# A change to a kernel

A Trainium2 kernel in raw Bass. Each change is traced through the code before it is run; then its result is given, and at the end why.

## The inputs

From the reference program:

~~~python
kernel_name = 'mk_macaron_d1_jaxref_r4_378d84'
~~~

The reference program's inputs, by name, type and shape:

~~~text
L0_attn_x: float32 [4, 1024, 256]
L0_attn_log_dt: float32 [256]
L0_attn_log_A_real: float32 [256, 32]
L0_attn_A_imag: float32 [256, 32]
L0_attn_C_real: float32 [256, 32]
L0_attn_C_imag: float32 [256, 32]
L0_attn_W: float32 [256, 256]
L0_attn_b: float32 [256]
L0_ffn_w1_w: float32 [1024, 256]
L0_ffn_w1_s: float32 [1024]
L0_ffn_w2_w: float32 [1024, 256]
L0_ffn_w2_s: float32 [1024]
L0_ffn_h1_w: float32 [1024, 1024]
L0_ffn_h1_s: float32 [1024]
L0_ffn_h2_w: float32 [1024, 1024]
L0_ffn_h2_s: float32 [1024]
L0_ffn_w3_w: float32 [256, 1024]
L0_ffn_w3_s: float32 [256]
~~~

## The kernel

This version passes the check below. Parts that the changes do not touch are left out, as marked.

~~~python
from contextlib import ExitStack
import concourse.bass as bass
import numpy as np
from concourse import mybir
ALU = mybir.AluOpType
ACT = mybir.ActivationFunctionType
F32 = mybir.dt.float32
F32R = mybir.dt.float32r
I32 = mybir.dt.int32
AX_X = mybir.AxisListType.X
P = 128
B, L, D, N2, HID = 4, 1024, 256, 32, 1024
TOK = L // 2
TILES = 2 * B
ALL = 2 * TILES
J = TOK // P
KD = D // P
KH = HID // P
# ... lines 19 to 34 stand in the diff
AHEAD = 4
PER_U = 3 * KH
ACT_SLOTS = 3
# ... lines 38 to 47 stand in the diff
def shape_constants():
    i = np.arange(P)
    two = np.pi * np.outer(2 * i + 1, i) / 256
# ... lines 51 to 53 left out
    tables = np.stack([c2, s2, c2.T, s2.T, np.cos(four), np.sin(four)], 1)
# ... lines 55 to 57 left out
    ci = c.copy()
    ci[0, 0] = 0.0
    cd, sd = c[:, 0].copy(), s[:, 0].copy()
    cd[0], sd[0] = 0.0, 0.5 / L
    s = s * np.array([-1.0 if b in NEG else 1.0 for b in FREQ])
    is_re = ((i % 64) < 32).astype(float)
# ... lines 64 to 78 stand in the diff
    return T * KH + m + 1
# ... lines 80 to 84 left out
    return (T - 4) // 2 if T in (6, 8, 10, 12) else None
# ... lines 86 to 95 stand in the diff
        return 11, 12
    if second_of(T):
# ... lines 98 to 115 stand in the diff
        for k in range(PER_U):
            if k == norm2_at(T)[0]:
                calls.append(("second", T - 1))
# ... lines 119 to 122 left out
def build(nc, a, out):
    ctx = ExitStack()
    with ctx:
        def sem(name):
            return ctx.enter_context(nc.semaphore(name))
        def scratch(name, shape):
            return nc.dram_tensor(name, shape, F32, kind="Internal").ap()
        x1_d, x2_d = scratch("x1_d", (TILES * TOK, D)), scratch("x2_d", (TILES * TOK, D))
# ... lines 131 to 136 stand in the diff
        size = lambda shape: 4 * int(np.prod(shape[1:]))
        def zone(start, *tensors):
            made = []
            for name, shape, *dt in tensors:
                made.append(nc.alloc_sbuf_tensor_at(name, shape, dt[0] if dt else F32, offset=base + start))
                start += (size(shape) + 31) // 32 * 32
            assert start <= arena_bytes - 32, (start, arena_bytes)
            return (*made, start)
# ... lines 145 to 147 left out
        raws, _ = zone(0, ("raws", [P, WEIGHTS]))
        assert _ == W0
        scales, s3, ident, flip, small, single, flag, expo, stats, mv, vare, rstd, X0 = zone(
# ... lines 151 to 155 left out
        hid_a_hi, hid_a_lo, hid_b_hi, hid_b_lo, xin, act_o, gz, Z0 = zone(
# ... lines 157 to 159 left out
        HB = X0 + 2 * 4 * KH * TOK
        zf, low, _ = zone(HB, ("zf", [P, KD, TOK]), ("low", [P, CHUNK], I32))
# ... lines 162 to 164 left out
        zb, wb, fb, tt, ks, tables, _ = zone(
            Z0, ("zb", [P, 8, D]), ("wb", [P, 8, D]), ("fb", [P, 8, D]), ("tt", [P, 4, D]),
            ("ks", [P, 2, 4, D]), ("tables", [P, 6, P]))
        TAB0 = Z0 + 4 * D * (8 + 8 + 8 + 4 + 8)
# ... lines 169 to 184 stand in the diff
        s_placed, s_raw_d, s_raw, s_scales, s_ahead = (sem(n) for n in (
# ... lines 186 to 195 stand in the diff
            "s_zt", "s_zhi", "s_zlo", "s_u", "s_act", "s_gate", "s_ghi", "s_glo", "s_hi", "s_split", "s_o", "s_upd",
            "s_x"))
        s_zb, s_dv, s_r4, s_rb, s_ef, s_cpe, s_xe, s_ei, s_sce, s_uvp = (sem(n) for n in (
            "s_zb", "s_dv", "s_r4", "s_rb", "s_ef", "s_cpe", "s_xe", "s_ei", "s_sce", "s_uvp"))
        s_of, s_cpo, s_ab, s_oi, s_sco, s_inv, s_yt, s_tr, s_g, s_pj, s_x2, s_x2st = (sem(n) for n in (
            "s_of", "s_cpo", "s_ab", "s_oi", "s_sco", "s_inv", "s_yt", "s_tr", "s_g", "s_pj", "s_x2", "s_x2st"))
        s_prod, s_pre, s_preo, s_wt, s_xc, s_bias = (sem(n) for n in (
            "s_prod", "s_pre", "s_preo", "s_wt", "s_xc", "s_bias"))
        s_mir, s_l1k, s_turn, s_kfin = (sem(n) for n in ("s_mir", "s_l1k", "s_turn", "s_kfin"))
# ... lines 205 to 207 left out
        def bank(i, n=1):
            return ps[:, i:i + n, :].rearrange("p a b -> p (a b)")
# ... lines 210 to 215 left out
        def place(c):
            at = c * CHUNK
            for t in (w1, w2, h1, h2, w3):
                flat = t[:, :, :].rearrange("p k n -> p (k n)")
                n = flat.shape[1]
# ... lines 221 to 228 stand in the diff
                for c in range(first, last):
                    sp.dma_start(raws[:, chunk(c)], a["weights"][:, chunk(c)]).then_inc(s_w[c], 16)
            sp.dma_start(gz[:, :, :], rows(a["x"], 0)).then_inc(s_xg, 16)
            sp.dma_start(ident[:, :], a["ident"]).then_inc(s_ident, 16)
            sp.dma_start(scales[:, :, :], a["scales"]).then_inc(s_scales, 16)
            load_weights(0, 2)
            sp.dma_start(s3[:, :], a["w3_s"]).then_inc(s_const, 16)
# ... lines 236 to 244 stand in the diff
                sp.dma_start(w_d, a["weights"]).then_inc(s_raw_d, 16)
# ... lines 246 to 248 left out
                at = 0
                for t in (w1, w2, h1, h2, w3):
                    flat = t[:, :, :].rearrange("p k n -> p (k n)")
                    sp.dma_start(flat.bitcast(F32), w_d[:, at:at + flat.shape[1]]).then_inc(s_raw, 16)
# ... lines 253 to 285 left out
            def load_batch(c):
# ... lines 287 to 291 left out
                for g in range(2):
                    sp.dma_start(zb[:, g * J:(g + 1) * J], rows(z2_d, 2 * (c - 1) + g)).then_inc(s_zb, 16)
            def store_batch(c):
# ... lines 295 to 300 stand in the diff
                    store_batch(second_of(T - 1))
                if T:
                    store_x(T - 1)
                if T == 5:
# ... lines 305 to 312 stand in the diff
                    load_residual(T)
# ... lines 314 to 319 left out
                elif second:
# ... lines 321 to 324 left out
                    sp.wait_ge(s_inv, second)
                    sp.dma_start(wt, a["proj"]).then_inc(s_wt, 16)
                    sp.dma_start(bias, a["bias"]).then_inc(s_wt, 16)
                    sp.wait_ge(s_yt, second)
                    for g in range(2):
                        sp.dma_start(wb[:, g * J:(g + 1) * J], rows(x1_d, 2 * (second - 1) + g)).then_inc(s_xc, 16)
                    if T <= TILES:
                        load_residual(T)
                    if second < B:
# ... lines 334 to 339 stand in the diff
        def _(pool):
            G = nc.gpsimd
            G.memset(ones[:, :], 1.0)
            G.memset(expo[:, :], -0.5).then_inc(s_one, 1)
            pool.wait_ge(s_one, 1)
            def inverse_root(which, tile):
                n = NORMS[which, tile]
                pool.wait_ge(s_stat, n + 1)
                G.tensor_tensor(rstd[:, :], vare[:, :], expo[:, :], ALU.pow).then_inc(s_rstd, 1)
            def norms(T):
                if norm2_at(T)[0] >= 0:
# ... lines 351 to 433 stand in the diff
                    inverse_root("first", T + 1)
                    pool.wait_ge(s_xc, 32 * second)
                    pool.wait_ge(s_wt, 32 * second)
                    for g in range(2):
                        half = wb[:, g * J:(g + 1) * J]
# ... lines 439 to 449 left out
        def _(act):
            A = nc.scalar.activation
            def hidden(T, k, func, scale):
# ... lines 453 to 461 left out
                A(act_o[:, k % ACT_SLOTS], bank(source), func, scale=scale).then_inc(s_act, 1)
            def load_table(func):
                A(warm[:, :], scales[:, 0, 0:1], func)
            def gated_high(T, m):
                act.wait_ge(s_gate, at_gate(T, m))
                A(hid_a_hi[:, m], gated[:, m % 2], ACT.Copy).then_inc(s_ghi, 1)
            def z_high(T):
# ... lines 469 to 501 stand in the diff
            def copy_odd(c):
                act.wait_ge(s_of, c + 1)
                A(tt[:, 0:2], units(5), ACT.Copy)
                A(tt[:, 2:4], units(6), ACT.Copy).then_inc(s_cpo, 1)
# ... lines 506 to 523 left out
            def finish_taps(i):
                act.wait_ge(s_turn, i + 1)
                if i:
                    A(ks[:, i % 2, 0], ks[:, i % 2, 3], ACT.Copy)
# ... lines 528 to 538 stand in the diff
                    if k == 19:
                        copy_odd(0)
                    for i, after in enumerate((16, 16, 18, 19, 23, 23)):
# ... lines 542 to 558 left out
            for T in range(ALL):
# ... lines 560 to 567 left out
# ... lines 568 to 578 stand in the diff
# ... lines 579 to 585 left out
        def _(dve):
            V = nc.vector
            steps = [0]
            def step(ins):
                ins.then_inc(s_step, 1)
                steps[0] += 1
                dve.wait_ge(s_step, steps[0])
            dv = [0]
            def mark(ins):
                ins.then_inc(s_dv, 1)
                dv[0] += 1
            def marked():
# ... lines 598 to 696 stand in the diff
# ... lines 697 to 710 left out
            def norms(T, k):
                if k == norm2_at(T)[0]:
                    norm_begin(xin, "second", T - 1)
                if k == norm2_at(T)[1]:
                    dve.wait_ge(s_xst, 16 * T)
                    norm_end(xin, "second", T - 1, s_z2)
                if k == norm1_at(T)[0] and T + 1 < ALL:
                    dve.wait_ge(s_xg, 16 * (T + 2))
# ... lines 719 to 753 stand in the diff
# ... lines 754 to 763 left out
            def fold_again():
                marked()
                pairs = wb[:, :, :].rearrange("p (t h j) d -> p t h (j d)", t=2, h=2)
                half = lambda i: zb[:, 4 * i:4 * i + 4].rearrange("p (t j) d -> p t (j d)", t=2)
# ... lines 768 to 1026 left out
            for T in range(ALL):
# ... lines 1028 to 1038 left out
                if T == 0:
# ... lines 1040 to 1043 left out
                    V.tensor_copy(flag[0:1, :], ps[0:1, 4, 0:1]).then_inc(s_flag, 1)
# ... lines 1045 to 1051 stand in the diff
                    z_low(T + 1)
# ... lines 1053 to 1069 left out
        def _(pe):
# ... lines 1071 to 1078 left out
            def product(o, weight, cols, act_, n, dt, after=None):
                for k in range(n):
                    if after:
                        after(k)
                    for i, part in enumerate(act_):
                        last = MM(o, weight[:, k, cols].bitcast(dt), part[:, k].bitcast(dt),
                                  start=(k == 0 and i == 0), stop=(k == n - 1 and i == len(act_) - 1))
                return last
# ... lines 1087 to 1127 left out
            def hidden_end(k, done):
                weight, cols, (hi, lo) = of_hidden(k)
                MM(bank(k % 4), weight[:, KH - 1, cols], lo[:, KH - 1], start=False, stop=True).then_inc(done, 1)
            def layer_three(T, dt):
                pe.wait_ge(s_act, at_u(T, PER_U - 1))
                for j in range(J):
                    o = ps[:, 2 + j // 2, (j % 2) * D:(j % 2 + 1) * D]
                    for k in range(KH):
                        if j == 0:
                            pe.wait_ge(s_split, at_split(T, 2 * KH + k))
                        for i, part in enumerate((hid_a_hi, hid_a_lo)):
# ... lines 1139 to 1161 stand in the diff
            def quarters(o, sine, cosine, x, done):
                MM(ps[:, o, 0:D], tables[:, sine], x[0], start=True, stop=True)
# ... lines 1164 to 1232 left out
            def feed_forward(dt, made):
                for T in range(ALL):
# ... lines 1235 to 1237 left out
                            layer_one(T, m, dt)
# ... lines 1239 to 1245 stand in the diff
                        pe.wait_ge(s_act, at_u(T, PER_U - 3))
# ... lines 1247 to 1275 left out
def spectrum_at(i):
# ... lines 1277 to 1283 stand in the diff
    import concourse.bacc as _bacc
# ... lines 1285 to 1312 left out
~~~

## The check

Each version is built for the chip and then run in the instruction-level simulator with its race detector on. The run must end, and the outputs must be finite and agree with the reference within bounds. A version can fail by a data race, a semaphore race, a deadlock, NaN or inf, wrong values, a read of memory that it has not written, or a refusal by the build. The simulator fills memory that was never written with NaN and refuses most reads of bytes that still belong to an earlier tile.

## Change 1, to the kernel above

~~~diff
--- before.py
+++ after.py
@@ -19,16 +19,16 @@
 EPS = 1e-5
 MAGIC = 1.5 * 2.0 ** 23
 TWO_PI_DOWN = float(np.nextafter(np.float32(2 * np.pi), np.float32(0)))
+PI_DOWN = TWO_PI_DOWN / 2
 INV_TWO_PI = float(1 / (2 * np.pi))
 LOG2E, LN2_HI, LN2_LO = 1.4426950408889634, 0.693359375, -2.12194440e-4
 A8 = L // P
-CH = 8
-SUBS = P // CH
-HALFP = P // 2
-DBL = 7
-SEEDS = DBL + 3
+SEEDS = 10
 EXPS = SEEDS // 2
-KPAR = 2 * A8 + 1 + DBL
+NV, NU = 8, 4
+PIECE = 16
+PIECES = P // PIECE
+SPAN = NU * NV
 CHUNK = 2048
 WEIGHTS = (2 * KD + 2 * KH) * HID + KH * D
 N_CHUNKS = WEIGHTS // CHUNK
@@ -38,10 +38,9 @@
 FREQ = (0, 4, 2, 6, 1, 5, 3, 7)
 NEG = (3, 6, 7)
 C_C, C_S, C_NCI, C_CD, C_SD = 0, 8, 16, 24, 25
-C_PH = 26
-C_MRE, C_MIM = 27, 29
-C_C4, C_S4, C_CA, C_SA = 31, 32, 33, 35
-N_SMALL = 37
+C_M, C_N, C_H, C_RE, C_IM, C_NRE = 26, 27, 28, 30, 31, 32
+C_C4, C_S4, C_CA, C_SA = 33, 34, 35, 37
+N_SMALL = 39
 def groups():
     i = np.arange(P)
     return [i, 255 - i, 511 - i, 256 + i, 1023 - i, 768 + i, 512 + i, 767 - i]
@@ -64,15 +63,11 @@
     half = i // 64
     quarter = np.pi * (2 * i + 1) / 1024
     eighth = [np.pi * (2 * n + 1) / 2048 for n in (i, 255 - i)]
-    cols = [c, s, -ci, cd[:, None], sd[:, None], 0.25 * is_re[:, None],
-            np.stack([2.0 * is_re * (half == h) for h in (0, 1)], 1),
-            np.stack([-2.0 * (1 - is_re) * (half == h) for h in (0, 1)], 1),
+    cols = [c, s, -ci, cd[:, None], sd[:, None],
+            np.stack([2.0 * is_re, -2.0 * (1 - is_re), half == 0, half == 1, is_re, 1 - is_re, -is_re], 1),
             np.cos(quarter)[:, None], np.sin(quarter)[:, None],
             np.stack([np.cos(e) for e in eighth], 1), np.stack([np.sin(e) for e in eighth], 1)]
-    return {"tables": tables, "small": np.concatenate(cols, 1), "taps": np.broadcast_to(np.arange(P), (P, P)),
-            "taps8": np.broadcast_to(P * np.arange(A8), (P, A8)), "ident": np.eye(P), "flip": np.eye(P)[::-1]}
-def seed_at(k):
-    return k // 2 + EXPS * (k % 2)
+    return {"tables": tables, "small": np.concatenate(cols, 1), "ident": np.eye(P), "flip": np.eye(P)[::-1]}
 def at_u(T, k):
     return T * PER_U + k + 1
 def at_gate(T, m):
@@ -86,10 +81,10 @@
 def norm1_at(T):
     if T == 0:
         return 13, 14
-    if T == 1:
-        return 13, 15
-    if T in (2, 3):
-        return 15, 17
+    if T in (1, 2):
+        return 13, 14
+    if T == 3:
+        return 17, 18
     if T == 4:
         return 19, 20
     if first_of(T):
@@ -98,18 +93,18 @@
         return 13, 14
     return 12, 13
 def norm2_at(T):
-    if T == 1:
+    if T in (1, 2):
         return 11, 12
-    if T in (2, 3):
-        return 11, 13
+    if T == 3:
+        return 12, 13
     if T == 4:
         return 18, 19
     if first_of(T):
         return (19, 20) if T <= TILES else (-1, -1)
     return (20, 21) if 4 < T <= TILES else (-1, -1)
-def turned_at(T):
-    return {1: {20: 0, 22: 1}, 2: {8 + 2 * i: 2 + i for i in range(8)},
-            3: {8 + 2 * i: 10 + i for i in range(6)}}.get(T, {})
+MADE = {(2, 17): 0, (2, 19): 1, (2, 21): 2, (3, 8): 3, (3, 9): 4, (3, 10): 5, (3, 11): 6, (3, 14): 7}
+MASKED = {(2, 18): 0, (2, 20): 1, (2, 22): 2, (3, 9): 3, (3, 10): 4, (3, 11): 5, (3, 12): 6, (3, 15): 7}
+MULTIPLIED = {(2, 20): 0, (2, 22): 1, (3, 8): 2, (3, 11): 3, (3, 12): 4, (3, 13): 5, (3, 14): 6, (3, 17): 7}
 def norm_calls():
     calls = [("first", 0)]
     for T in range(ALL):
@@ -131,6 +126,7 @@
         z2_d = scratch("z2_d", (TILES * TOK, D))
         w_d = scratch("w_d", (P, WEIGHTS))
         k_d = scratch("k_d", (P, 8, 4, D))
+        t_d = scratch("t_d", (P, 8 * D))
         arena_bytes = (nc.sbuf_usable_end - nc.sbuf_base - 64) // 32 * 32
         arena = ctx.enter_context(nc.sbuf_tensor("arena", [P, arena_bytes // 4], F32))
         base = (nc.sbuf_base - arena_bytes + 31) // 32 * 32
@@ -169,16 +165,21 @@
         C2F, S2F, C2T, S2T, C4, S4 = range(6)
         ga = fb[:, :, :].rearrange("p u d -> p (u d)").rearrange("p (k t) -> p k t", k=KD)
         wt, bias = tt[:, 0:KD], tt[:, KD]
-        par, taps, _ = zone(TAB0, ("par", [P, 5, P]), ("taps", [P, P]))
-        kp, K1 = zone(Z0, ("kp", [P, P, KPAR]))
+        par, _ = zone(TAB0, ("par", [P, 5, P]))
         tmp, ea, ek, er, et, _ = zone(
-            K1, ("tmp", [P, 21, P]), ("ea", [P, SEEDS, P]), ("ek", [P, EXPS, P]), ("er", [P, EXPS, P]),
+            Z0, ("tmp", [P, 21, P]), ("ea", [P, SEEDS, P]), ("ek", [P, EXPS, P]), ("er", [P, EXPS, P]),
             ("et", [P, EXPS, P]))
-        tap8, taps8, _ = zone(K1 + 4 * P * (21 + SEEDS), ("tap8", [P, 4, HALFP, A8]), ("taps8", [P, A8]))
+        vre, vim, ure, uim, ZS = zone(
+            Z0, ("vre", [P, 2, P, NV]), ("vim", [P, 2, P, NV]), ("ure", [P, 2, P, NU]), ("uim", [P, 2, P, NU]))
+        assert _ <= ZS
+        sn, cs, x12, _ = zone(ZS, ("sn", [P, SEEDS, P]), ("cs", [P, SEEDS, P]), ("x12", [P, 2, P]))
         assert _ <= TAB0
-        ph, dec, table, _ = zone(K1, ("ph", [P, 2, CH, P]), ("dec", [P, CH, P]), ("table", [P, 2, CH, P]))
-        assert _ <= TAB0 - 4 * D * 4
-        kt = zb[:, :, :].rearrange("p u d -> p (u d)").rearrange("p (i j a) -> p i j a", j=2, a=A8)
+        xt, et1, et2, _ = zone(ZS, ("xt", [P, 2, P, NU]), ("et1", [P, P, NU]), ("et2", [P, P, NU]))
+        gm, tab, gr, pt, _ = zone(ZS, ("gm", [P, PIECE, 2, SPAN]), ("tab", [P, 2, PIECE, SPAN]),
+                                  ("gr", [P, PIECE, SPAN]), ("pt", [P, PIECE, SPAN]))
+        assert _ <= TAB0
+        ct, _ = zone(TAB0, ("ct", [P, 2, P, 3]))
+        kt = zb[:, :, :].rearrange("p u d -> p (u d)").rearrange("p (g r j a) -> p g r j a", g=4, j=2, a=A8)
         ps = ctx.enter_context(nc.psum_tensor("ps", [P, 8, 512], F32))
         s_w = [sem(f"s_w{c}") for c in range(N_CHUNKS)]
         s_ident, s_const, s_par, s_taps, s_tab = (sem(n) for n in ("s_ident", "s_const", "s_par", "s_taps", "s_tab"))
@@ -186,10 +187,9 @@
             "s_placed", "s_raw_d", "s_raw", "s_scales", "s_ahead"))
         s_one, s_low, s_wmax, s_wsum, s_flag, s_s3 = (sem(n) for n in (
             "s_one", "s_low", "s_wmax", "s_wsum", "s_flag", "s_s3"))
-        s_step, s_arg, s_fun, s_seeds, s_pstep, s_arg8, s_sin8, s_coef, s_kp, s_prep = (sem(n) for n in (
-            "s_step", "s_arg", "s_fun", "s_seeds", "s_pstep", "s_arg8", "s_sin8", "s_coef", "s_kp", "s_prep"))
-        s_phase, s_dbl, s_rnd, s_red, s_sin, s_table, s_tap, s_kt = (sem(n) for n in (
-            "s_phase", "s_dbl", "s_rnd", "s_red", "s_sin", "s_table", "s_tap", "s_kt"))
+        s_step, s_arg, s_fun, s_seed, s_copied, s_units, s_tabled, s_turned, s_factor, s_masked = (sem(n) for n in (
+            "s_step", "s_arg", "s_fun", "s_seed", "s_copied", "s_units", "s_tabled", "s_turned", "s_factor", "s_masked"))
+        s_tap, s_kev, s_kd, s_kt = (sem(n) for n in ("s_tap", "s_kev", "s_kd", "s_kt"))
         s_xg, s_xr, s_xst, s_z2st = (sem(n) for n in ("s_xg", "s_xr", "s_xst", "s_z2st"))
         s_bn, s_mv, s_stat, s_rstd, s_z, s_z2 = (sem(n) for n in ("s_bn", "s_mv", "s_stat", "s_rstd", "s_z", "s_z2"))
         s_zt, s_zhi, s_zlo, s_u, s_act, s_gate, s_ghi, s_glo, s_hi, s_split, s_o, s_upd, s_x = (sem(n) for n in (
@@ -221,8 +221,6 @@
                 if at < n:
                     return flat[:, at:at + CHUNK]
                 at -= n
-        turns = kp[:, :, 2 * A8]
-        coefficients = ((tmp[:, 19], tmp[:, 20]), (tmp[:, 2], tmp[:, 3]))
         @block.sync
         def _(sp):
             def load_weights(first, last):
@@ -236,9 +234,7 @@
             sp.dma_start(small[:, :], a["small"]).then_inc(s_const, 16)
             load_weights(2, N_CHUNKS)
             sp.dma_start(par[:, :, :], a["s4d"]).then_inc(s_par, 16)
-            sp.dma_start(taps8[:, :], a["taps8"]).then_inc(s_par, 16)
             sp.dma_start(xin[:, :, :], rows(a["x"], 0)).then_inc(s_xr, 16)
-            sp.dma_start(taps[:, :], a["taps"]).then_inc(s_taps, 16)
             sp.dma_start(flip[:, :], a["flip"]).then_inc(s_taps, 16)
             sp.wait_ge(s_flag, 1)
             with sp.If(sp.value_load(flag[0:1, 0:1], min_val=0, max_val=0xFFF * P) != 0):
@@ -295,6 +291,14 @@
                 sp.wait_ge(s_x2, c)
                 for g in range(2):
                     sp.dma_start(rows(x2_d, 2 * (c - 1) + g), wb[:, g * J:(g + 1) * J]).then_inc(s_x2st, 16)
+            def turn_taps():
+                sp.wait_ge(s_kev, 1)
+                sp.dma_start(t_d, wb[:, :, :].rearrange("p u d -> p (u d)")).then_inc(s_kd, 16)
+                sp.wait_ge(s_kd, 16)
+                by_block = t_d.rearrange("(g t) (b f) -> b t g f", g=4, b=4)
+                for b in range(4):
+                    home = zb[32 * b:32 * b + 32].rearrange("t u d -> t (u d)").rearrange("t (g f) -> t g f", g=4)
+                    sp.dma_start(home, by_block[b]).then_inc(s_kt, 16)
             for T in range(ALL):
                 first, second = first_of(T), second_of(T)
                 if second_of(T - 1):
@@ -305,8 +309,7 @@
                     load_batch(1)
                 load_next(T)
                 if T == 4:
-                    sp.wait_ge(s_phase, SUBS)
-                    sp.wait_ge(s_prep, 1)
+                    sp.wait_ge(s_tabled, 1)
                     sp.dma_start(tables[:, :, :], a["tables"]).then_inc(s_tab, 16)
                     for i in range(4):
                         store_taps(i)
@@ -334,6 +337,8 @@
                         load_batch(second + 1)
                 else:
                     load_residual(T)
+                if T == 3:
+                    turn_taps()
             store_x(ALL - 1)
             sp.wait_ge(s_xst, 16 * ALL)
         @block.gpsimd
@@ -351,83 +356,15 @@
                     inverse_root("second", T - 1)
                 if T + 1 < ALL:
                     inverse_root("first", T + 1)
-            steps = [0]
-            def step(ins):
-                ins.then_inc(s_pstep, 1)
-                steps[0] += 1
-                pool.wait_ge(s_pstep, steps[0])
-            def lift8(x, h):
-                return x[:, h * HALFP:(h + 1) * HALFP].unsqueeze(2).to_broadcast([P, HALFP, A8])
-            def angles8(h):
-                pool.wait_ge(s_seeds, 1)
-                pool.wait_ge(s_par, 32)
-                step(G.tensor_tensor(tap8[:, 3], lift8(turns, h),
-                                     taps8[:, :].unsqueeze(1).to_broadcast([P, HALFP, A8]), ALU.mult))
-                for i, quarter_ in enumerate((0.25, 0.0)):
-                    step(G.tensor_scalar(tap8[:, 2], tap8[:, 3], quarter_, MAGIC, ALU.add, ALU.add))
-                    step(G.tensor_scalar(tap8[:, 2], tap8[:, 2], MAGIC, quarter_, ALU.subtract, ALU.subtract))
-                    step(G.tensor_tensor(tap8[:, i], tap8[:, 3], tap8[:, 2], ALU.subtract))
-                pool.sem_inc(s_arg8, 1)
-            def powers8(h):
-                growth = tap8[:, 2]
-                step(G.memset(growth[:, :, 0:1], 1.0))
-                for k in range(3):
-                    n = 1 << k
-                    seed = ea[:, seed_at(DBL + k), h * HALFP:(h + 1) * HALFP]
-                    step(G.tensor_tensor(growth[:, :, n:2 * n], growth[:, :, 0:n],
-                                         seed.unsqueeze(2).to_broadcast([P, HALFP, n]), ALU.mult))
-                pool.wait_ge(s_sin8, 2 * h + 2)
-                lre, lim = tap8[:, 3], tap8[:, 0]
-                step(G.tensor_tensor(lre, tap8[:, 0], growth, ALU.mult))
-                step(G.tensor_tensor(lim, tap8[:, 1], growth, ALU.mult))
-                pool.wait_ge(s_coef, 1)
-                for i, (x1_, x2_) in enumerate(coefficients):
-                    step(G.tensor_tensor(tap8[:, 1], lift8(x1_, h), lre, ALU.mult))
-                    step(G.tensor_tensor(tap8[:, 2], lift8(x2_, h), lim, ALU.mult))
-                    step(G.tensor_tensor(kp[:, h * HALFP:(h + 1) * HALFP, i * A8:(i + 1) * A8], tap8[:, 1], tap8[:, 2],
-                                         ALU.add))
-                pool.sem_inc(s_kp, 1)
-            def phase(c):
-                if c >= 2:
-                    pool.wait_ge(s_table, c - 1)
-                G.tensor_tensor(ph[:, c % 2], kp[:, c * CH:(c + 1) * CH, 2 * A8:2 * A8 + 1].to_broadcast([P, CH, P]),
-                                taps[:, :].unsqueeze(1).to_broadcast([P, CH, P]), ALU.mult).then_inc(s_phase, 1)
-            def doubles(c):
-                if c:
-                    pool.wait_ge(s_table, c)
-                for k in range(DBL):
-                    n = 1 << k
-                    seed = kp[:, c * CH:(c + 1) * CH, 2 * A8 + 1 + k:2 * A8 + 2 + k].to_broadcast([P, CH, n])
-                    G.tensor_tensor(dec[:, :, n:2 * n], dec[:, :, 0:n], seed, ALU.mult).then_inc(s_dbl, 1)
-                    pool.wait_ge(s_dbl, c * DBL + k + 1)
             inverse_root("first", 0)
-            inverse_root("first", 1)
-            angles8(0)
-            powers8(0)
-            inverse_root("second", 0)
-            inverse_root("first", 2)
-            angles8(1)
-            powers8(1)
-            pool.wait_ge(s_prep, 1)
-            pool.wait_ge(s_taps, 32)
-            step(G.memset(dec[:, :, 0:1], 1.0))
-            phase(0)
-            phase(1)
-            doubles(0)
-            phase(2)
-            for T in (2, 3):
-                mine = turned_at(T)
-                for k in range(KH, PER_U):
-                    if k in mine:
-                        doubles(mine[k] - 1)
-                        if mine[k] + 1 < SUBS:
-                            phase(mine[k] + 1)
-                    if k == norm2_at(T)[1]:
-                        inverse_root("second", T - 1)
-                    if k == norm1_at(T)[1]:
-                        inverse_root("first", T + 1)
-            doubles(SUBS - 1)
-            norms(4)
+            norms(0)
+            norms(1)
+            pool.wait_ge(s_seed, 1)
+            for powers, value in ((vre, 1.0), (vim, 0.0), (ure, 1.0), (uim, 0.0)):
+                last = G.memset(powers[:, :, :, 0:1], value)
+            last.then_inc(s_units, 1)
+            for T in (2, 3, 4):
+                norms(T)
             for T in range(5, ALL):
                 first, second = first_of(T), second_of(T)
                 if second:
@@ -469,33 +406,47 @@
                 act.wait_ge(s_zt, T + 1)
                 target = zhi if T else zf[:, :, :]
                 A(target.rearrange("p k n -> p (k n)"), bank(0, 2), ACT.Copy).then_inc(s_zhi, 1)
-            def sines8(h):
-                act.wait_ge(s_arg8, h + 1)
-                for i in (0, 1):
-                    A(tap8[:, i], tap8[:, i], ACT.Sin, scale=TWO_PI_DOWN).then_inc(s_sin8, 1)
+            def sines():
+                act.wait_ge(s_arg, 3)
+                A(sn[:, :], cs[:, :], ACT.Sin, scale=TWO_PI_DOWN).then_inc(s_fun, 1)
+                act.wait_ge(s_fun, 4)
+                A(cs[:, :], cs[:, :], ACT.Sin, scale=PI_DOWN).then_inc(s_fun, 1)
+            def copy_seeds(homes, v, k):
+                for home, seeds in zip(homes, (cs, sn)):
+                    A(home[:, :, :, v], seeds[:, k:k + EXPS + 1:EXPS], ACT.Copy).then_inc(s_copied, 1)
             def prepare(T, k):
-                if T == 0 and k == 11:
+                if T == 0 and k == 10:
                     act.wait_ge(s_arg, 1)
                     A(et[:, 0:2], er[:, 0:2], ACT.Tanh, scale=0.5).then_inc(s_fun, 1)
-                if T == 0 and k == 16:
+                if T == 0 and k == 13:
                     act.wait_ge(s_arg, 2)
-                    A(et[:, 0:EXPS], er[:, 0:EXPS], ACT.Tanh, scale=0.5).then_inc(s_fun, 1)
+                    for i in range(EXPS):
+                        last = A(ea[:, i], tmp[:, 9], ACT.Copy, scale=float(4 ** i))
+                    last.then_inc(s_fun, 1)
                 if T == 0 and k == 19:
-                    act.wait_ge(s_arg, 3)
+                    act.wait_ge(s_arg, 4)
+                    A(et[:, :], er[:, :], ACT.Tanh, scale=0.5)
                     A(tmp[:, 5], tmp[:, 9], ACT.Tanh, scale=0.5).then_inc(s_fun, 1)
-                    for i in (2, 3, 4):
-                        A(tmp[:, 4 + i], tmp[:, i], ACT.Sin, scale=TWO_PI_DOWN).then_inc(s_fun, 1)
-                if T == 1 and k == 2:
-                    sines8(0)
-                if T == 1 and k == 15:
-                    sines8(1)
-            def sines(T, k):
-                c = turned_at(T).get(k - 2)
-                if c is None and k == KH and T > 1:
-                    c = turned_at(T - 1).get(PER_U - 2)
-                if c is not None:
-                    act.wait_ge(s_red, c + 1)
-                    A(ph[:, c % 2], ph[:, c % 2], ACT.Sin, scale=TWO_PI_DOWN).then_inc(s_sin, 1)
+                if T == 1 and k == 19:
+                    act.wait_ge(s_seed, 1)
+                    copy_seeds((vre, vim), 1, 0)
+                    copy_seeds((vre, vim), 2, 1)
+                if T == 1 and k == 20:
+                    copy_seeds((vre, vim), 4, 2)
+                    copy_seeds((ure, uim), 1, 3)
+                    copy_seeds((ure, uim), 2, 4)
+                if T == 2 and k == 10:
+                    act.wait_ge(s_tabled, 1)
+                    A(xt[:, 0], uim[:, 0], ACT.Copy, scale=small[:, C_NRE:C_NRE + 1])
+                    A(xt[:, 1], ure[:, 0], ACT.Copy, scale=small[:, C_RE:C_RE + 1]).then_inc(s_turned, 1)
+                if (T, k) in MASKED:
+                    n = MASKED[T, k]
+                    act.wait_ge(s_factor, n + 1)
+                    if n:
+                        act.wait_ge(s_tap, n)
+                    for j in range(2):
+                        last = A(gm[:, :, j], gr[:, :, :], ACT.Copy, scale=small[:, C_H + j:C_H + j + 1])
+                    last.then_inc(s_masked, 1)
             def copy_even(c):
                 act.wait_ge(s_ef, c + 1)
                 A(fb[:, 4:6], units(7), ACT.Copy).then_inc(s_cpe, 1)
@@ -528,11 +479,13 @@
                 A(ks[:, i % 2, 1], ks[:, i % 2, 2], ACT.Copy, scale=-1.0).then_inc(s_kfin, 1)
             def spectral(T, k):
                 first, second = first_of(T), second_of(T)
-                if T == 3 and k == PER_U - 2:
-                    act.wait_ge(s_tap, SUBS)
-                    for i in (0, 2):
-                        last = A(zb[:, 2 * i:2 * i + 4].rearrange("p u d -> p (u d)"), bank(4 + i, 2), ACT.Copy)
-                    last.then_inc(s_kt, 1)
+                if T == 3 and k == 17:
+                    act.wait_ge(s_tap, PIECES)
+                    sums = ps[:, 4:8, :].rearrange("p n c -> p (n c)").rearrange("p (f a b) -> p b f a", a=A8, b=4)
+                    homes = wb[:, :, :].rearrange("p u d -> p (u d)").rearrange("p (b f a) -> p b f a", b=4, a=A8)
+                    for b in range(4):
+                        last = A(homes[:, b], sums[:, b], ACT.Copy)
+                    last.then_inc(s_kev, 1)
                 if T == 4:
                     if k == 15:
                         copy_even(0)
@@ -568,11 +521,12 @@
                 if T == 0:
                     for c in (0, 1, 8, 9, 10):
                         round_weights(c)
+                if T == 1:
+                    sines()
                 load_table(ACT.Gelu)
                 for k in range(KH, PER_U):
                     hidden(T, k, ACT.Gelu, scales[:, k // KH + 1, k % KH:k % KH + 1])
                     prepare(T, k)
-                    sines(T, k)
                     spectral(T, k)
                 load_table(ACT.Silu)
                 if T + 1 < ALL:
@@ -598,99 +552,171 @@
                 dve.wait_ge(s_dv, dv[0])
             def col(i):
                 return small[:, i:i + 1]
-            def reduce_turns(out_, x, r, quarter_):
-                step(V.tensor_scalar(r, x, quarter_, MAGIC, ALU.add, ALU.add))
-                step(V.tensor_scalar(r, r, MAGIC, quarter_, ALU.subtract, ALU.subtract))
-                return V.tensor_tensor(out_, x, r, ALU.subtract)
-            def exp_reduce(x, n):
-                k_, r_ = ek[:, 0:n], er[:, 0:n]
-                step(V.tensor_scalar(k_, x, LOG2E, 127.0, ALU.mult, ALU.add))
-                step(V.tensor_scalar(k_, k_, 254.0, 0.0, ALU.min, ALU.max))
-                step(V.tensor_scalar(k_, k_, MAGIC, -MAGIC - 127.0, ALU.add, ALU.add))
-                step(V.scalar_tensor_tensor(et[:, 0:n], k_, -LN2_HI, x, ALU.mult, ALU.add))
-                step(V.scalar_tensor_tensor(r_, k_, -LN2_LO, et[:, 0:n], ALU.mult, ALU.add))
-                step(V.tensor_scalar(k_, k_, MAGIC + 127.0, None, ALU.add))
-                return V.tensor_scalar(k_.bitcast(I32), k_.bitcast(I32), 23, None, ALU.logical_shift_left)
+            def exp_reduce(x, n, part):
+                k_, r_, h = ek[:, 0:n], er[:, 0:n], et[:, 0:n]
+                if part == 0:
+                    step(V.tensor_scalar(k_, x, LOG2E, 127.0, ALU.mult, ALU.add))
+                    step(V.tensor_scalar(k_, k_, 254.0, 0.0, ALU.min, ALU.max))
+                if part == 1:
+                    step(V.tensor_scalar(k_, k_, MAGIC, -MAGIC - 127.0, ALU.add, ALU.add))
+                    step(V.scalar_tensor_tensor(h, k_, -LN2_HI, x, ALU.mult, ALU.add))
+                    step(V.scalar_tensor_tensor(r_, k_, -LN2_LO, h, ALU.mult, ALU.add))
+                if part == 2:
+                    step(V.tensor_scalar(k_, k_, MAGIC + 127.0, None, ALU.add))
+                    return V.tensor_scalar(k_.bitcast(I32), k_.bitcast(I32), 23, None, ALU.logical_shift_left)
             def exp_finish(out_, n):
                 h, r_ = et[:, 0:n], er[:, 0:n]
-                step(V.tensor_scalar(r_, h, -1.0, 1.0, ALU.mult, ALU.add))
-                step(V.reciprocal(r_, r_))
                 step(V.scalar_tensor_tensor(r_, h, 1.0, r_, ALU.add, ALU.mult))
                 return V.tensor_tensor(out_, r_, ek[:, 0:n], ALU.mult)
             ldt, lar, ai, cr, ci = (par[:, i] for i in range(5))
             dt_, ar, decay = tmp[:, 0], tmp[:, 1], tmp[:, 9]
-            th, cosw, sinw, sinh = tmp[:, 5], tmp[:, 6], tmp[:, 7], tmp[:, 8]
+            th, versed = tmp[:, 5], tmp[:, 6]
             em1, nre, nim, q1, q2, qre, qim = (tmp[:, i] for i in (11, 12, 13, 14, 15, 16, 17))
             a2, mre, mim, mix = tmp[:, 18], tmp[:, 4], tmp[:, 10], tmp[:, 9]
             def cross(out_, x0, y0, x1, y1, op):
                 V.tensor_tensor(q1, x0, y0, ALU.mult)
                 step(V.tensor_tensor(q2, x1, y1, ALU.mult))
                 step(V.tensor_tensor(out_, q1, q2, op))
+            def power(k):
+                return cs[:, k:k + EXPS + 1:EXPS], sn[:, k:k + EXPS + 1:EXPS]
+            def product(out_, x, y, temp, part):
+                (x0, x1), (y0, y1) = x, (y if part == 0 else y[::-1])
+                V.tensor_tensor(out_[part], x0, y0, ALU.mult)
+                step(V.tensor_tensor(temp, x1, y1, ALU.mult))
+                return V.tensor_tensor(out_[part], out_[part], temp, ALU.add if part else ALU.subtract)
+            def third_power(re, im):
+                return re[:, :, :, 3], im[:, :, :, 3]
             def prepare(T, k):
                 if T == 0 and k == 9:
-                    dve.wait_ge(s_par, 32)
-                    exp_reduce(par[:, 0:2], 2).then_inc(s_arg, 1)
+                    dve.wait_ge(s_par, 16)
+                    for part in range(3):
+                        last = exp_reduce(par[:, 0:2], 2, part)
+                    last.then_inc(s_arg, 1)
                 if T == 0 and k == 11:
                     dve.wait_ge(s_fun, 1)
+                    step(V.tensor_scalar(er[:, 0:2], et[:, 0:2], -1.0, 1.0, ALU.mult, ALU.add))
+                    step(V.reciprocal(er[:, 0:2], er[:, 0:2]))
+                if T == 0 and k == 12:
                     step(exp_finish(tmp[:, 0:2], 2))
-                    step(V.scalar_tensor_tensor(decay, ar, -1.0, dt_, ALU.mult, ALU.mult))
+                    V.scalar_tensor_tensor(decay, ar, -1.0, dt_, ALU.mult, ALU.mult).then_inc(s_arg, 1)
                     step(V.tensor_tensor(tmp[:, 10], ai, dt_, ALU.mult))
-                    V.tensor_scalar(turns, tmp[:, 10], INV_TWO_PI, None, ALU.mult)
-                    for i in range(EXPS):
-                        last = V.tensor_scalar(ea[:, i], decay, float(4 ** i), None, ALU.mult)
+                    step(V.tensor_scalar(cs[:, 0], tmp[:, 10], INV_TWO_PI, None, ALU.mult))
+                if T == 0 and k == 15:
+                    for first, n in ((1, 1), (2, 2), (4, 1), (5, 5)):
+                        step(V.tensor_scalar(cs[:, first:first + n], cs[:, 0:n], float(2 ** first), None, ALU.mult))
+                    step(V.tensor_scalar(sn[:, :], cs[:, :], MAGIC, -MAGIC, ALU.add, ALU.add))
+                if T == 0 and k == 16:
+                    V.tensor_tensor(cs[:, :], cs[:, :], sn[:, :], ALU.subtract).then_inc(s_arg, 1)
+                    dve.wait_ge(s_fun, 2)
+                    exp_reduce(ea[:, 0:EXPS], EXPS, 0)
+                if T == 0 and k == 17:
+                    exp_reduce(ea[:, 0:EXPS], EXPS, 1)
+                if T == 0 and k == 18:
+                    exp_reduce(ea[:, 0:EXPS], EXPS, 2).then_inc(s_arg, 1)
+                if T == 0 and k == 19:
+                    V.tensor_tensor(a2, ar, ar, ALU.mult)
+                    step(V.tensor_tensor(q1, ai, ai, ALU.mult))
+                    step(V.tensor_tensor(q2, a2, q1, ALU.add))
+                    step(V.reciprocal(a2, q2))
+                if T == 0 and k == 20:
+                    dve.wait_ge(s_fun, 3)
+                    step(V.tensor_scalar(er[:, :], et[:, :], -1.0, 1.0, ALU.mult, ALU.add))
+                if T == 0 and k in (20, 21):
+                    for i in range(EXPS)[0 if k == 20 else 2:2 if k == 20 else EXPS]:
+                        last = V.reciprocal(er[:, i], er[:, i])
                     step(last)
-                if T == 0 and k == 12:
-                    exp_reduce(ea[:, 0:EXPS], EXPS).then_inc(s_arg, 1)
-                if T == 0 and k == 15:
-                    step(reduce_turns(tmp[:, 2], turns, tmp[:, 11], 0.25))
-                    step(reduce_turns(tmp[:, 3], turns, tmp[:, 11], 0.0))
-                if T == 0 and k == 16:
-                    step(V.tensor_scalar(tmp[:, 10], turns, 0.5, None, ALU.mult))
-                    reduce_turns(tmp[:, 4], tmp[:, 10], tmp[:, 11], 0.0).then_inc(s_arg, 1)
-                if T == 0 and k == 17:
-                    dve.wait_ge(s_fun, 2)
+                if T == 1 and k == 8:
                     step(exp_finish(ea[:, 0:EXPS], EXPS))
                     step(V.tensor_tensor(ea[:, EXPS:], ea[:, 0:EXPS], ea[:, 0:EXPS], ALU.mult))
-                if T == 0 and k == 18:
-                    for i in range(DBL):
-                        last = V.tensor_copy(kp[:, :, 2 * A8 + 1 + i], ea[:, seed_at(i)])
-                    last.then_inc(s_seeds, 1)
-                if T == 0 and k == 20:
-                    dve.wait_ge(s_fun, 6)
+                if T == 1 and k == 9:
+                    dve.wait_ge(s_fun, 5)
+                    step(V.scalar_tensor_tensor(cs[:, :], cs[:, :], -2.0, cs[:, :], ALU.mult, ALU.mult))
+                    step(V.tensor_copy(versed, cs[:, 0]))
+                    step(V.tensor_scalar(cs[:, :], cs[:, :], 1.0, None, ALU.add))
+                if T == 1 and k == 10:
                     step(V.tensor_scalar(q1, th, -1.0, 1.0, ALU.mult, ALU.add))
                     step(V.reciprocal(q2, q1))
                     step(V.scalar_tensor_tensor(em1, th, 2.0, q2, ALU.mult, ALU.mult))
-                    step(V.tensor_tensor(q1, sinh, sinh, ALU.mult))
-                    step(V.tensor_tensor(q2, em1, cosw, ALU.mult))
-                    V.scalar_tensor_tensor(nre, q1, -2.0, q2, ALU.mult, ALU.add)
-                    step(V.scalar_tensor_tensor(nim, em1, 1.0, sinw, ALU.add, ALU.mult))
-                if T == 0 and k == 21:
-                    step(V.tensor_tensor(a2, ar, ar, ALU.mult))
-                    step(V.tensor_tensor(q1, ai, ai, ALU.mult))
-                    step(V.tensor_tensor(q2, a2, q1, ALU.add))
-                    step(V.reciprocal(a2, q2))
-                if T == 0 and k == 22:
+                    step(V.tensor_tensor(q2, em1, cs[:, 0], ALU.mult))
+                    V.tensor_tensor(nre, q2, versed, ALU.add)
+                    step(V.scalar_tensor_tensor(nim, em1, 1.0, sn[:, 0], ALU.add, ALU.mult))
+                if T == 1 and k == 15:
                     cross(mre, cr, nre, ci, nim, ALU.subtract)
                     cross(mim, cr, nim, ci, nre, ALU.add)
-                if T == 0 and k == 23:
+                if T == 1 and k == 16:
                     cross(mix, mim, ai, mre, ar, ALU.subtract)
                     step(V.tensor_tensor(qre, mix, a2, ALU.mult))
                     cross(mix, mim, ar, mre, ai, ALU.add)
                     step(V.scalar_tensor_tensor(qim, mix, -1.0, a2, ALU.mult, ALU.mult))
-                if T == 1 and k in (4, 5):
-                    i = k - 4
-                    x1_, x2_ = coefficients[i]
-                    V.tensor_scalar(q1, qim, col(C_MIM + i), None, ALU.mult)
-                    step(V.tensor_scalar(q2, qim, col(C_MRE + i), None, ALU.mult))
-                    V.scalar_tensor_tensor(x1_, qre, col(C_MRE + i), q1, ALU.mult, ALU.add)
-                    last = V.scalar_tensor_tensor(x2_, qre, col(C_MIM + i), q2, ALU.mult, ALU.subtract)
-                    if i:
-                        last.then_inc(s_coef, 1)
+                if T == 1 and k == 17:
+                    V.tensor_scalar(q1, qim, col(C_N), None, ALU.mult)
+                    step(V.tensor_scalar(q2, qim, col(C_M), None, ALU.mult))
+                    V.scalar_tensor_tensor(x12[:, 0], qre, col(C_M), q1, ALU.mult, ALU.add)
+                    step(V.scalar_tensor_tensor(x12[:, 1], qre, col(C_N), q2, ALU.mult, ALU.subtract))
+                if T == 1 and k in (17, 18):
+                    seeds = (sn, cs)[k - 17][:, :].rearrange("p (i h) q -> p i h q", h=2)
+                    sizes = ea[:, :].rearrange("p (h i) q -> p i h q", h=2)
+                    last = V.tensor_tensor(seeds, seeds, sizes, ALU.mult)
+                    if k == 17:
+                        step(last)
+                    else:
+                        last.then_inc(s_seed, 1)
+                if T == 1 and k == 19:
+                    dve.wait_ge(s_seed, 1)
+                    for part in range(2):
+                        step(product(third_power(vre, vim), power(0), power(1), ct[:, :, :, 0], part))
+                if T == 1 and k == 20:
+                    for part in range(2):
+                        step(product(third_power(ure, uim), power(3), power(4), ct[:, :, :, 0], part))
+                if (T, k) in ((1, 21), (2, 8)):
+                    part = 2 - T
+                    if T == 1:
+                        dve.wait_ge(s_copied, 4)
+                    x = vre[:, :, :, 1:4], vim[:, :, :, 1:4]
+                    y = [h.unsqueeze(3).to_broadcast([P, 2, P, 3]) for h in power(2)]
+                    last = product((vre[:, :, :, 5:8], vim[:, :, :, 5:8]), x, y, ct[:, :, :, :], T - 1)
+                    if T == 1:
+                        step(last)
+                    else:
+                        last.then_inc(s_tabled, 1)
+                if T == 2 and k == 10:
+                    dve.wait_ge(s_tabled, 1)
+                    dve.wait_ge(s_copied, 10)
+                    dve.wait_ge(s_units, 1)
+                    V.tensor_tensor(et1[:, :, :], lift(1), uim[:, 1], ALU.mult)
+                    step(V.tensor_tensor(et2[:, :, :], lift(0), uim[:, 1], ALU.mult))
+                    step(V.tensor_tensor(uim[:, 1], lift(1), ure[:, 1], ALU.mult))
+                if T == 2 and k == 15:
+                    step(V.tensor_tensor(uim[:, 1], uim[:, 1], et2[:, :, :], ALU.subtract))
+                    step(V.tensor_tensor(ure[:, 1], lift(0), ure[:, 1], ALU.mult))
+                    step(V.tensor_tensor(ure[:, 1], ure[:, 1], et1[:, :, :], ALU.add))
+                if T == 2 and k == 16:
+                    dve.wait_ge(s_turned, 1)
+                    V.scalar_tensor_tensor(ure[:, 0], ure[:, 0], col(C_IM), xt[:, 0], ALU.mult, ALU.add)
+                    step(V.scalar_tensor_tensor(uim[:, 0], uim[:, 0], col(C_IM), xt[:, 1], ALU.mult, ALU.add))
+                if (T, k) in MADE:
+                    make_factors(MADE[T, k])
+            def lift(i):
+                return x12[:, i].unsqueeze(2).to_broadcast([P, P, NU])
+            def make_factors(n):
+                q = slice(n * PIECE, (n + 1) * PIECE)
+                wide = [P, PIECE, NU, NV]
+                for s_, out_ in ((0, tab[:, n % 2]), (1, gr[:, :, :])):
+                    if s_ == 0 and n >= 2:
+                        dve.wait_ge(s_tap, n - 1)
+                    if s_ == 1 and n:
+                        dve.wait_ge(s_masked, n)
+                    out_ = out_.rearrange("p q (u v) -> p q u v", v=NV)
+                    extra = pt[:, :, :].rearrange("p q (u v) -> p q u v", v=NV)
+                    for to, u, v in ((out_, (uim, ure)[s_], vre), (extra, (ure, uim)[s_], vim)):
+                        last = V.tensor_tensor(to, u[:, s_, q].unsqueeze(3).to_broadcast(wide),
+                                                v[:, s_, q].unsqueeze(2).to_broadcast(wide), ALU.mult)
+                    step(last)
+                    last = V.tensor_tensor(out_, out_, extra, ALU.add)
+                    if s_:
+                        last.then_inc(s_factor, 1)
                     else:
                         step(last)
-                if T == 1 and k == 19:
-                    dve.wait_ge(s_kp, 2)
-                    dve.sem_inc(s_prep, 1)
             def norm_begin(x, which, tile):
                 n = NORMS[which, tile]
                 for j in range(J):
@@ -719,35 +745,14 @@
                     norm_begin(gz, "first", T + 1)
                 if k == norm1_at(T)[1] and T + 1 < ALL:
                     norm_end(gz, "first", T + 1, s_z)
-            def turn_steps(c):
-                p_, r_ = ph[:, c % 2], table[:, c % 2]
-                dve.wait_ge(s_phase, c + 1)
-                if c >= 2:
-                    dve.wait_ge(s_tap, c - 1)
-                V.tensor_scalar(r_, p_, col(C_PH), MAGIC, ALU.add, ALU.add).then_inc(s_rnd, 1)
-                dve.wait_ge(s_rnd, 2 * c + 1)
-                V.tensor_scalar(r_, r_, MAGIC, col(C_PH), ALU.subtract, ALU.subtract).then_inc(s_rnd, 1)
-                dve.wait_ge(s_rnd, 2 * c + 2)
-                V.tensor_tensor(p_, p_, r_, ALU.subtract).then_inc(s_red, 1)
-            def table_step(c):
-                dve.wait_ge(s_sin, c + 1)
-                dve.wait_ge(s_dbl, (c + 1) * DBL)
-                V.tensor_tensor(table[:, c % 2], ph[:, c % 2], dec[:, :, :], ALU.mult).then_inc(s_table, 1)
-            def tap_tables(T, k):
-                c = turned_at(T).get(k)
-                if c is not None:
-                    if c:
-                        table_step(c - 1)
-                    turn_steps(c)
-                if T == 3 and k == 20:
-                    table_step(SUBS - 1)
             def fold_taps(m):
-                plain = lambda i: kt[:, :, :, i].rearrange("p i j -> p j i")
-                mirror = lambda n: ps[:, 4 + n // 2, (n % 2) * D:(n % 2 + 1) * D].rearrange("p (j i) -> p j i", j=2)
+                plain = lambda i: kt[:, :, :, :, i].rearrange("p g r j -> p j r g")
+                channels = lambda x: x.rearrange("p (j r g) -> p j r g", j=2, g=4)
+                mirror = lambda n: channels(ps[:, 4 + n // 2, (n % 2) * D:(n % 2 + 1) * D])
                 j = m // 2
                 near, far = ((plain(0), mirror(3)), (mirror(0), plain(6)), (mirror(1), plain(4)),
                              (plain(2), mirror(2)))[j]
-                target = wb[:, 4 * (m % 2) + j].rearrange("p (j i) -> p j i", j=2)
+                target = channels(wb[:, 4 * (m % 2) + j])
                 if m == 0:
                     dve.wait_ge(s_mir, 1)
                 last = V.tensor_tensor(target, near, far, ALU.subtract if m % 2 else ALU.add)
@@ -1045,7 +1050,6 @@
                 for k in range(KH, PER_U):
                     split(T, k)
                     prepare(T, k)
-                    tap_tables(T, k)
                     spectral(T, k)
                     norms(T, k)
                 if T + 1 < ALL:
@@ -1139,23 +1143,21 @@
                             last = MM(o, part[:, k, j * P:(j + 1) * P].bitcast(dt), w3[:, k].bitcast(dt),
                                       start=(k == 0 and i == 0), stop=(k == KH - 1 and i == 1))
                 last.then_inc(s_o, 1)
-            def tap_step(c):
-                pe.wait_ge(s_table, c + 1)
-                for i in range(c * CH, (c + 1) * CH):
-                    last = MM(ps[:, 4 + i // 32, (i % 32) * 2 * A8:(i % 32 + 1) * 2 * A8], table[:, c % 2, i % CH, :],
-                              kp[:, i, 0:2 * A8], start=True, stop=True)
+            def multiply_taps(n):
+                pe.wait_ge(s_masked, n + 1)
+                for i in range(PIECE):
+                    r, g = divmod(n * PIECE + i, 4)
+                    width = 2 * SPAN
+                    at = r % 8 * width
+                    last = MM(ps[SPAN * g:SPAN * (g + 1), 4 + r // 8, at:at + width], tab[:, n % 2, i],
+                              gm[:, i].rearrange("p j a -> p (j a)"), start=True, stop=True)
                 last.then_inc(s_tap, 1)
-            def tap_steps(T, k):
-                c = turned_at(T).get(k - 2) if k > KH else turned_at(T - 1).get(PER_U - 2)
-                if c:
-                    tap_step(c - 1)
-                if T == 3 and k == 22:
-                    tap_step(SUBS - 1)
             def mirror_taps():
-                pe.wait_ge(s_kt, 1)
+                pe.wait_ge(s_kt, 16 * 4)
+                pe.wait_ge(s_taps, 16)
                 for n, i in enumerate((1, 3, 5, 7)):
                     last = MM(ps[:, 4 + n // 2, (n % 2) * D:(n % 2 + 1) * D], flip[:, :],
-                              kt[:, :, :, i].rearrange("p i j -> p j i"), start=True, stop=True)
+                              kt[:, :, :, :, i].rearrange("p g r j -> p j r g"), start=True, stop=True)
                 last.then_inc(s_mir, 1)
             def flat(x):
                 return x.rearrange("p u d -> p (u d)")
@@ -1239,7 +1241,8 @@
                     for k in range(KH if T else KH + made, PER_U):
                         if T == 0 and k == 2 * KH:
                             pe.wait_ge(s_placed, N_CHUNKS)
-                        tap_steps(T, k)
+                        if (T, k) in MULTIPLIED:
+                            multiply_taps(MULTIPLIED[T, k])
                         spectral(T, k)
                         hidden(T, k, dt)
                     if T + 1 < ALL:
@@ -1277,7 +1280,7 @@
     return slice(2 * i, 2 * i + 2) if i < 4 else slice(2 * (i - 4), 2 * (i - 4) + 2)
 NAMES = {"x": (TILES * TOK, D), "weights": (P, WEIGHTS), "scales": (P, 4, KH), "w3_s": (P, D),
          "s4d": (P, 5, P), "proj": (P, KD, D), "bias": (P, D), "tables": (P, 6, P),
-         "small": (P, N_SMALL), "taps": (P, P), "taps8": (P, A8), "ident": (P, P), "flip": (P, P)}
+         "small": (P, N_SMALL), "ident": (P, P), "flip": (P, P)}
 def blocks(m):
     return m.reshape(-1, P, m.shape[-1]).transpose(1, 0, 2)
 def kernel(**inputs):
~~~

### Trace

1. Hunks, in order.
- Constants: KPAR, CH and DBL go; NV=8, NU=4, PIECE=16, SPAN=32 arrive. Columns of `small` are renumbered, N_SMALL 39.
- Norm slots, and the schedules MADE, MASKED, MULTIPLIED.
- DRAM scratch `t_d`. Zones at Z0, ZS and TAB0: vre, vim, ure, uim, sn, cs, x12, xt, et1, et2, gm, tab, gr, pt, ct; a new `kt` view.
- Semaphores s_seed, s_copied, s_units, s_tabled, s_turned, s_factor, s_masked, s_kev, s_kd.
- Sync: taps loads removed, `turn_taps`, tables wait on s_tabled.
- Pool: most work removed, four memsets with s_units added.
- ACT: `sines`, `copy_seeds`, `prepare`, masks, evacuation of PSUM banks 4 to 7.
- DVE: `prepare`, `make_factors`, `fold_taps`. PE: `multiply_taps`, `mirror_taps`.

2. Columns. 8+8+8+1+1=26, then seven: M 26, N 27, H 28 and 29, RE 30, IM 31, NRE 32; then 33, 34, 35-36, 37-38. Total 39. The row grows from 148 to 156 bytes, both padded to 160, so later offsets stay.

3. Space. tmp 10752, ea 5120, ek, er and et 2560 each: 23552. vre 8192, vim 8192, ure 4096, uim 4096: ZS = Z0+24576, so `assert _ <= ZS` holds. sn, cs and x12 take 11264; gm 4096, tab 4096, gr 2048 and pt 2048 take 12288. TAB0 is Z0+36864, exactly ZS+12288. ct takes 3072, the size of `tables`. Everything fits.

4. Does the early T=0 chain read too soon? s_arg counts: k9 gives 1, k12 (decay) 2, k16 3, k18 4. s_fun counts: tanh 1, ea copies 2, second tanh pair 3, `sines` 4 and 5. ACT at k13 waits 2, at k19 waits 4. DVE waits 1 at k11, 2 at k16, 3 at k20, 5 at T=1 k9. Each wait stands after its producer in the schedule, so no cycle. decay (tmp 9) is overwritten by `mix` only at T=1 k16, after s_fun 5.

5. Arithmetic. cs[k] = 2^k turns: 0, 1, 2-3, 4, 5-9. ea[h*5+i] holds exp(2^(2i+h)·decay), and the two rearranges match seed 2i+h with it. `versed` is -2 sin²(πx), and cs becomes versed+1. The slices of `power(k)` are k and k+5, giving lags 1 to 31 and 32 times that. Slots of v: 1 and 2 copied, 3 product, 4 copied, 5:8 as 1:4 times seed 2. For half 1, ure' = x1·ure + x2·uim and uim' = x2·ure - x1·uim, so `gr` is x1·Re + x2·Im. For half 0, RE partitions give Re and the others Im. Correct values.

6. Overwrites at T=1 k19. ACT and Pool wait `s_seed` 1, DVE too, before tmp and ea are overlaid. The last reader of ea is the k18 product that increments s_seed, and the tmp readers were stepped earlier. ct overlays par, whose last read is at k16. Clean.

7. Who writes slot 0 of ure and uim, and before which reads? Pool: `last = G.memset(powers[:, :, :, 0:1], value)` over four tensors, then `last.then_inc(s_units, 1)`. DVE at (2,10) has `dve.wait_ge(s_units, 1)` before reading. ACT at (2,10) has only `act.wait_ge(s_tabled, 1)` before `A(xt[:, 0], uim[:, 0], ACT.Copy, ...)` and `A(xt[:, 1], ure[:, 0], ...)`. These read all four u slots of half 0, slot 0 included.

8. Does s_tabled carry the memset indirectly? It is incremented by DVE at (2,8). Before that, DVE waits s_seed, s_copied 4 and its own steps, none of them from Pool after the memsets. Pool's other signal near the memsets is s_rstd: `norms(1)` stands before the memsets, and the next, `norms(2)`, needs s_stat from DVE at norm2_at(2)=(11,12), later than k 10. DVE's own s_units wait sits at (2,10), after s_tabled is given, and ACT's k=10 body follows `hidden(2,10)`, which PE feeds from layer-one outputs. DVE's `split(2,10)` itself follows ACT's work. No printed line orders the Pool memset before the ACT read. The engines run independently and only semaphores order them, as the Trainium skill's big-picture page states. The memset will normally be long done, so values would be right, but the accesses are unordered.

9. Are ACT's other operands covered? Slot 3 comes from DVE and is under s_tabled. Slots 1 and 2 are ACT's own copies at (1,20), many `hidden` round trips earlier. Their memory overlay xt over sn: DVE's last sn read is (2,8), under s_tabled. Only slot 0 stays open.

10. Factor pipeline. make(n) waits s_tap n-1 for tab and s_masked n for gr; mask(n) waits s_factor n+1 and s_tap n; multiply(n) waits s_masked n+1. First: DVE (2,17), ACT (2,18), PE (2,20). Middle: n=4 is made at (3,9) with s_tap 3 and s_masked 4; ACT (3,10) waits s_tap 4, given by PE at (3,11) before `hidden`, and PE needs s_masked 4 from ACT (3,9). Last: made (3,14), masked (3,15), multiplied (3,17). Each wait reaches an earlier slot or PE's next one, so no deadlock. pt over x12: x12's last read was stepped at (2,15).

11. PE output. `ps[32g:32g+32, 4+r//8, ...]`, r 0 to 31, width 64, eight per bank: banks 4 to 7 filled once. Column start partitions 0, 32, 64 and 96 are those the TensorE page allows. Every matmul has start and stop set, so cleared written-bits hurt nothing.

12. Turning. Columns are (r j)(a b), lag = 128a+32b+t. ACT writes wb as (b f a); t_d rows are (g t); each home takes partitions 32b+t with (g, r, j, a), as `kt` reads. s_kev 1, s_kd 16 and s_kt 64 are all full counts. wb is rewritten only by `fold_taps` after s_mir, behind s_kt. The flip wait of 16 matches its only remaining load.

13. Weighing: layout, algebra, pipeline and DMA hand-offs close. What stays open is ACT's read of slot 0 of uim and ure at (2,10) against Pool's memset, with s_units waited only by DVE. The forecast is that the race detector reports this pair.

Verdict before the run: it fails with a data race (chance of passing: 20 in 100).

### Result

The version failed with a data race.

~~~text
RaceCondition: Single-core race (core 0)
READ(uim_91) without proper synchronization with prior op WRITE(uim_91) which is Pool instruction #15, but this READ is only synchronized with Pool instructions through #11.
Prior Instruction I-422 :  PL Memset out=[dt.float32@uim_91_set:[[1024, 128], [4, 256]]] mode=Const constant=0  update:S[s_units]++1
Current Instruction I-776 : ACT Activation wait:S[s_tabled]>=1 out=[dt.float32@xt_95_set:[[1024, 128], [1, 512]]] in=[dt.float32@uim_91_set:[[1024, 128], [1, 512]], 0, dt.float32@small_59_set+32:[[39, 128], [1, 1]], 0] func=ActivationFunctionType.Copy 
  Fi
~~~

## Trying a fix

Steps 7 and 8 found this. I-776 is ACT's `A(xt[:, 0], uim[:, 0], ...)`, waiting only for `s_tabled` 1. I-422 is Pool's `uim` memset, Pool instruction #15. ACT is synchronized only through #11, so the reader itself needs `s_units` 1.

~~~diff
--- before.py
+++ after.py
@@ -438,4 +438,5 @@
                 if T == 2 and k == 10:
                     act.wait_ge(s_tabled, 1)
+                    act.wait_ge(s_units, 1)
                     A(xt[:, 0], uim[:, 0], ACT.Copy, scale=small[:, C_NRE:C_NRE + 1])
                     A(xt[:, 1], ure[:, 0], ACT.Copy, scale=small[:, C_RE:C_RE + 1]).then_inc(s_turned, 1)
~~~

I-422 carries the only increment of `s_units`, so a wait for 1 orders that memset and the earlier `ure` one before both ACT reads. No count changes. Pool reaches the memsets after `norms(1)` and `s_seed` 1, neither of which needs ACT's work at (2,10), so no cycle arises. DVE already waits for `s_units` before its factors. The remaining risk is a later race or wrong value that the first report hid. Chance of passing: 85 in 100.

The patched version passed the check.

The patched version passed, which confirms the missing `s_units` order and shows the simulator asked for no further wait; it was not run on a chip. The patch cures the fault and keeps the whole change. The one wait also covers the `ure` read, since the `uim` memset comes last. All it gives up is ACT's freedom to start these copies before Pool's memsets finish.

## Why change 1 failed

The rule comes from the message and from the Trainium skill's architecture overview: engines run independently and only semaphores order them. Of Pool's work, a wait for `s_tabled` passes on only what DVE knew when it raised it; DVE's own `dve.wait_ge(s_units, 1)` comes later, at (2,10). The kernel before the change had neither these memsets nor this read.

A chip lacks the ordering too. If Pool ran late, ACT would copy stale slot 0 values into `xt`.

The trace in hindsight. Steps 7 and 8 decided it: they hold, and the run of the patched version bears them out.

Step 10 is false in "Each wait reaches an earlier slot or PE's next one": DVE's make(4) at (3,9) waits `s_masked` 4, given by ACT in the same slot (3,9), make(5) at (3,10) waits for ACT's (3,10), and make(6) at (3,11) for ACT's (3,11). No deadlock follows on the printed lines, and the patched version ended.

Step 9 closed slots 1 and 2 on "many `hidden` round trips earlier", though the round-trip code is partly left out. The patched version has no ACT wait for `s_copied` and passed, so the simulator accepts the order that is already there. The pass also supports the trace's value checks in the simulator.

To carry over. When a buffer's slots are filled by several engines, list every writer for each reader, and check that each reading engine itself waits for, or inherits, the completion of every writer's work. A wait held by another consumer does not help if the signal it passes on was given before that wait.
